# A change to a kernel

A Trainium2 kernel in raw Bass. Each change is traced through the code before it is run; then its result is given, and at the end why.

## The inputs

From the reference program:

~~~python
kernel_name = 'mk_adaln_attn_ffn_d1_seqx_r8_ec3b6a'
~~~

The reference program's inputs, by name, type and shape:

~~~text
x: float32 [8, 128, 256]
cond_2048: float32 [8, 256]
L0_cond_coupling: float32 [256, 256]
L0_cond_bias: float32 [256]
L0_attn_qkv: float32 [256, 768]
L0_attn_o_proj: float32 [256, 256]
L0_attn_gamma: float32 [256]
L0_attn_beta: float32 [256]
L0_cond2_Wq: float32 [16, 128, 8]
L0_cond2_Wk: float32 [16, 128, 8]
L0_cond2_Wv: float32 [16, 128, 8]
L0_cond2_Wo: float32 [128, 128]
L0_ffn_w_gate_up: float32 [2048, 256]
L0_ffn_w_down: float32 [256, 1024]
~~~

## The kernel

This version passes the check below. Parts that the changes do not touch are left out, as marked.

~~~python
from contextlib import ExitStack
import concourse.bass as bass
from concourse import mybir
P = 128
B, T, N = 8, 128, 256
NC = N // P
COLS = NC * B
TOK = B * T
HALF = 512
INTER = 1024
NJ = INTER // P
HEADS, DK = 16, 8
DT = 0.01
EPS_P = 0.08
ALPHA, BETA, CLAMP = 0.7, 0.8, 20.0
P_SHIFT = ALPHA / BETA
E2 = 0.5 * DT * EPS_P
LN_EPS = 1e-5
NEG = -1e30
MASKED = -3e38
STEP = [0.5 * DT, 0.5 * DT, DT, DT / 6.0]
LINEAR = [0.5 * DT, 0.5 * DT, DT, 1.0 / 3.0 + DT / 6.0]
CUBIC = [0.5 * DT / 3.0, 0.5 * DT / 3.0, DT / 3.0, DT / 18.0]
ALU = mybir.AluOpType
ACT = mybir.ActivationFunctionType
# ... lines 26 to 28 left out
AX_X = mybir.AxisListType.X
EXPONENT = 0x7F800000
def fhn_attention_ffn(nc, x_feat, x_tok, cond_feat, cond_row, coupling_t, bias, wq_t, wk_t, wv_t,
                      wo, gamma, beta, wq2_t, wk2_t, wv2_t, wo2, w_gate_up_t, w_down_t, out):
    with ExitStack() as ctx:
        def sb(name, shape, dt=F32):
            return ctx.enter_context(nc.sbuf_tensor(name, shape, dt))
        def sem(name):
            return ctx.enter_context(nc.semaphore(name))
        psum = ctx.enter_context(nc.psum_tensor("psum", [P, 8, HALF], F32))
        hid = sb("hid", [P, NJ, TOK])
        shared = hid[:, :, :].rearrange("p (a h) n -> p a (h n)", h=2)
        xf = shared[:, 0, :].rearrange("p (t c) -> p t c", c=COLS)
        qtok = shared[:, 1, :].rearrange("p (b n) -> p b n", b=B)
        xn = shared[:, 2, :].rearrange("p (b n) -> p b n", b=B)
        z = shared[:, 3, :].rearrange("p (c n) -> p c n", c=NC)
        xt = sb("xt", [P, B, N])
        cf = sb("cf", [P, COLS])
        ct = sb("ct", [P, NC, N])
        bias_sb = sb("bias_sb", [P, NC])
# ... lines 49 to 54 left out
        hm = sb("hm", [P, B, N])
        wq2 = sb("wq2", [DK, P])
        wk2 = sb("wk2", [DK, P])
        wv2 = sb("wv2", [P, P])
        wo2_sb = sb("wo2_sb", [P, P])
        wgu = sb("wgu", [P, NC, 2 * INTER])
        wd = sb("wd", [P, NJ, N])
        ident = sb("ident", [P, P])
        causal = sb("causal", [P, T])
        cmax = sb("cmax", [P, 1])
        call = sb("call", [P, 1])
        cclip = sb("cclip", [P, 1])
        cexp = sb("cexp", [P, 1])
        cinv = sb("cinv", [P, 1])
        cscaled = sb("cscaled", [P, NC, N])
        c_hi = sb("c_hi", [P, NC, N], F16)
        c_lo = sb("c_lo", [P, NC, N], F16)
        gain = sb("gain", [P, 4])
        bias_d = sb("bias_d", [P, NC])
        drive = sb("drive", [P, T + 1, COLS])
        q = sb("q", [P, 4, COLS])
        qc = sb("qc", [P, COLS])
        p1 = sb("p1", [P, COLS])
        pu = sb("pu", [P, COLS])
        ps_ = sb("ps_", [P, COLS])
        p2 = sb("p2", [P, COLS])
        p3 = sb("p3", [P, COLS])
        p4 = sb("p4", [P, COLS])
        y = sb("y", [P, 4, COLS])
        g = sb("g", [P, 4, COLS])
        bq = sb("bq", [P, COLS])
        r3 = sb("r3", [P, COLS])
        v1 = sb("v1", [P, COLS])
        v2 = sb("v2", [P, COLS])
        v3 = sb("v3", [P, COLS])
        s1 = sb("s1", [P, COLS])
        s2 = sb("s2", [P, COLS])
        u = sb("u", [P, 4, COLS])
        base = sb("base", [P, 4, COLS])
        th = sb("th", [P, COLS])
        th_hi = sb("th_hi", [P, COLS], F16)
        th_lo = sb("th_lo", [P, COLS], F16)
        sq = sb("sq", [P, 4, COLS])
        trace = sb("trace", [P, T, COLS])
        wqk = sb("wqk", [P, NC, N])
        wvo = sb("wvo", [P, NC, N])
        resid = sb("resid", [P, B, N])
        stats = sb("stats", [P, B, 6])
        mv = sb("mv", [P, B, 2])
        vare = sb("vare", [P, B])
        std = sb("std", [P, B])
        rstd = sb("rstd", [P, B])
        xnt = sb("xnt", [P, NC, TOK])
        vo = sb("vo", [P, B, N])
        sm = sb("sm", [P, B, T])
        nmax = sb("nmax", [P, B])
        ex = sb("ex", [P, B, T])
        rsum = sb("rsum", [P, B])
        rinv = sb("rinv", [P, B])
        ext = sb("ext", [P, B, T])
        x1 = sb("x1", [P, B, N])
        a2 = sb("a2", [P, P])
# ... lines 117 to 136 left out
        attn_in = sem("attn_in")
        xt_in = sem("xt_in")
        hm_in = sem("hm_in")
        w2_in = sem("w2_in")
        ffn_in = sem("ffn_in")
        zeroed = sem("zeroed")
        consts = sem("consts")
        cmax_done = sem("cmax_done")
        call_done = sem("call_done")
        cprep = sem("cprep")
        c_split = sem("c_split")
        bias_done = sem("bias_done")
        drive_done = sem("drive_done")
        gain_done = sem("gain_done")
        q_ready = [sem(f"q_ready{s}") for s in range(4)]
        clip_ready = sem("clip_ready")
        pu_ready = sem("pu_ready")
        hi_ready = [sem(f"hi_ready{s}") for s in range(4)]
        tanh_ready = [sem(f"tanh_ready{s}") for s in range(4)]
        square_ready = [sem(f"square_ready{s}") for s in range(4)]
        lo_ready = [sem(f"lo_ready{s}") for s in range(4)]
        coupled = [sem(f"coupled{s}") for s in range(4)]
        linear_ready = [sem(f"linear_ready{s}") for s in range(4)]
        cubic_ready = [sem(f"cubic_ready{s}") for s in range(4)]
        base_ready = [sem(f"base_ready{s}") for s in range(4)]
        p_ready = [sem(f"p_ready{s}") for s in range(4)]
        g_ready = sem("g_ready")
        saved = sem("saved")
        folded = sem("folded")
        folded_out = sem("folded_out")
        km_done = sem("km_done")
        tq_ready = sem("tq_ready")
        tq_copied = sem("tq_copied")
        resid_done = sem("resid_done")
        stats_done = sem("stats_done")
        mv_done = sem("mv_done")
        var_done = sem("var_done")
        std_done = sem("std_done")
        rstd_done = sem("rstd_done")
        xn_done = sem("xn_done")
        xnt_psum = sem("xnt_psum")
        xnt_dve = sem("xnt_dve")
        xnt_act = sem("xnt_act")
        z_psum = sem("z_psum")
        z_dve = sem("z_dve")
        z_act = sem("z_act")
# ... lines 183 to 219 left out
        @block.sync
        def _(sp):
            sp.dma_start(ct[:, :, :], coupling_t).then_inc(ct_in, 16)
            sp.dma_start(cf[:, :], cond_feat).then_inc(cond_in, 16)
            sp.dma_start(bias_sb[:, :], bias).then_inc(bias_in, 16)
            sp.dma_start(xf[:, :, :], x_feat).then_inc(xf_in, 16)
            for dst, src in ((wqt, wq_t), (wkt, wk_t), (wvt, wv_t), (wo_sb, wo)):
                sp.dma_start(dst[:, :, :], src).then_inc(attn_in, 16)
            for dst, src in ((gam, gamma), (bet, beta)):
                sp.dma_start(dst[:, :], src).then_inc(attn_in, 16)
            sp.dma_start(wq2[:, :], wq2_t).then_inc(w2_in, 16)
            sp.dma_start(wk2[:, :], wk2_t).then_inc(w2_in, 16)
# ... lines 232 to 241 left out
                sp.dma_start(out[b, :, :], yout[:, b, :]).then_inc(out_done, 16)
            sp.wait_ge(out_done, 16 * B)
        @block.gpsimd
        def _(pool):
            nc.gpsimd.memset(ident[:, :], 0.0).then_inc(zeroed, 1)
            nc.gpsimd.memset(causal[:, :], 0.0).then_inc(zeroed, 1)
            pool.wait_ge(cmax_done, 1)
            nc.gpsimd.partition_all_reduce(call[:, :], cmax[:, :], P,
                                           bass.bass_isa.ReduceOp.max).then_inc(call_done, 1)
            pool.wait_ge(zeroed, 2)
            nc.gpsimd.affine_select(out=ident[:, :], in_=ident[:, :], compare_op=ALU.not_equal, fill=1.0,
                                    base=0, pattern=[[-1, P]], channel_multiplier=1).then_inc(consts, 1)
            nc.gpsimd.affine_select(out=causal[:, :], in_=causal[:, :], compare_op=ALU.is_ge, fill=MASKED,
                                    base=0, pattern=[[-1, T]], channel_multiplier=1).then_inc(consts, 1)
            pool.wait_ge(hm_in, 16)
            nc.gpsimd.tensor_scalar(km[:, :, :], hm[:, :, :], -1.0, 1.0, ALU.mult, ALU.add).then_inc(km_done, 1)
            pool.wait_ge(km_done, 1)
            nc.gpsimd.tensor_scalar(km[:, :, :], km[:, :, :], NEG, 1.0, ALU.mult, ALU.mult).then_inc(km_done, 1)
            pool.sem_inc(saved, 1)
            with pool.Fori(0, T) as t:
                pool.wait_ge(clip_ready, t + 2)
                nc.gpsimd.tensor_copy(trace[:, bass.ds(t, 1), :].rearrange("p a c -> p (a c)"),
                                      qc[:, :]).then_inc(saved, 1)
            pool.wait_ge(xt_in, 16)
            for i in range(4):
                pool.wait_ge(tq_copied, i + 1)
                nc.gpsimd.tensor_tensor(resid[:, 2 * i:2 * i + 2, :], xt[:, 2 * i:2 * i + 2, :],
                                        qtok[:, 2 * i:2 * i + 2, :], ALU.add).then_inc(resid_done, 1)
        @block.scalar
        def _(act):
            act.wait_ge(xf_in, 16)
            act.wait_ge(bias_done, 2)
            for c in range(NC):
                nc.scalar.activation(drive[:, 0:T, c * B:(c + 1) * B], xf[:, :, c * B:(c + 1) * B],
                                     ACT.Identity, bias=bias_d[:, c:c + 1],
                                     scale=0.5 * DT).then_inc(drive_done, 1)
            with act.Fori(0, T) as t:
                for s in range(4):
                    act.wait_ge(q_ready[s], t + 1)
                    nc.scalar.activation(th_hi[:, :], q[:, s, :], ACT.Tanh).then_inc(hi_ready[s], 1)
                    nc.scalar.activation(th[:, :], q[:, s, :], ACT.Tanh).then_inc(tanh_ready[s], 1)
                    if s == 0:
                        act.wait_ge(clip_ready, t + 1)
                    nc.scalar.activation(sq[:, s, :], qc[:, :] if s == 0 else q[:, s, :], ACT.Square,
                                         scale=CUBIC[s] ** 0.5).then_inc(square_ready[s], 1)
            for i in range(4):
                act.wait_ge(tq_ready, i + 1)
                nc.scalar.activation(qtok[:, 2 * i:2 * i + 2, :].rearrange("p a n -> p (a n)"),
                                     psum[:, i, :], ACT.Copy).then_inc(tq_copied, 1)
            act.wait_ge(var_done, 1)
            nc.scalar.activation(std[:, :], vare[:, :], ACT.Sqrt).then_inc(std_done, 1)
            act.wait_ge(attn_in, 16 * 6)
            for i in range(2):
                act.wait_ge(xnt_psum, i + 1)
                nc.scalar.activation(xnt[:, 1, i * HALF:(i + 1) * HALF], psum[:, 6 + i, :], ACT.Identity,
                                     bias=bet[:, 1:2], scale=gam[:, 1:2]).then_inc(xnt_act, 1)
            for i in range(2):
                act.wait_ge(z_psum, 2 * i + 2)
                nc.scalar.activation(z[:, 1, i * HALF:(i + 1) * HALF], psum[:, 2 + i, :],
                                     ACT.Copy).then_inc(z_act, 1)
            for i in range(2):
                act.wait_ge(vo_psum, 2 * i + 2)
                nc.scalar.activation(vo[:, 4 * i + 2:4 * i + 4, :].rearrange("p a n -> p (a n)"),
                                     psum[:, 5 + 2 * i, :], ACT.Copy).then_inc(vo_act, 1)
            for b in range(B):
                act.wait_ge(nmax_done, b // 4 + 1)
                nc.scalar.activation(ex[:, b, :], sm[:, b, :], ACT.Exp, bias=nmax[:, b:b + 1],
                                     accum_out=rsum[:, b:b + 1]).then_inc(ex_done, 1)
            act.wait_ge(ext_psum, 2)
            nc.scalar.activation(ext[:, 4:8, :].rearrange("p a n -> p (a n)"), psum[:, 3, :],
                                 ACT.Copy).then_inc(ext_act, 1)
            for i in range(4):
                act.wait_ge(z2_psum, i + 1)
                nc.scalar.activation(z2[:, 2 * i:2 * i + 2, :].rearrange("p a n -> p (a n)"),
                                     psum[:, i, :], ACT.Copy).then_inc(z2_act, 1)
            for i in range(4):
                act.wait_ge(vo2_psum, i + 1)
                nc.scalar.activation(vo2[:, 2 * i:2 * i + 2, :, :].rearrange("p a c n -> p (a c n)"),
                                     psum[:, 4 + i, :], ACT.Copy).then_inc(vo2_act, 1)
            for b in range(B):
                act.wait_ge(nmax2_done, b + 1)
                if b >= 2:
                    act.wait_ge(ext2_psum, b - 1)
                for c in range(NC):
                    nc.scalar.activation(ex2[:, b % 2, c, :], sm2[:, b % 2, c, :], ACT.Exp,
                                         bias=nmax2[:, b, c:c + 1],
                                         accum_out=sum2[:, b, c:c + 1]).then_inc(ex2_done, 1)
            for n in range(2 * NJ):
                act.wait_ge(gu_psum, n + 1)
                if n >= 2:
                    act.wait_ge(hid_done, n - 1)
                nc.scalar.activation(sg[:, n % 2, :], psum[:, 4 + 2 * (n % 2), :], ACT.Silu).then_inc(silu_done, 1)
        @block.vector
        def _(dve):
            stt = nc.vector.scalar_tensor_tensor
            dve.wait_ge(ct_in, 16)
            nc.vector.reduce_max(cmax[:, :], ct[:, :, :].rearrange("p c n -> p (c n)"), AX_X,
                                 apply_absolute_value=True).then_inc(cmax_done, 1)
            nc.vector.memset(drive[:, T, :], 0.0).then_inc(drive_done, 1)
            dve.wait_ge(bias_in, 16)
            nc.vector.tensor_scalar(bias_d[:, :], bias_sb[:, :], -P_SHIFT, 0.5 * DT, ALU.add,
                                    ALU.mult).then_inc(bias_done, 2)
            dve.wait_ge(call_done, 1)
            nc.vector.tensor_scalar(cclip[:, :], call[:, :], 2.0 ** -100, None, ALU.max).then_inc(cprep, 1)
            dve.wait_ge(cprep, 1)
            nc.vector.tensor_scalar(cexp[:, :].bitcast(U32), cclip[:, :].bitcast(U32), EXPONENT, None,
                                    ALU.bitwise_and).then_inc(cprep, 1)
            nc.vector.tensor_scalar(cinv[:, :].bitcast(U32), cclip[:, :].bitcast(U32), EXPONENT, EXPONENT,
                                    ALU.bitwise_and, ALU.bitwise_xor).then_inc(cprep, 1)
            dve.wait_ge(cprep, 3)
            nc.vector.tensor_scalar(cscaled[:, :, :], ct[:, :, :], cinv[:, 0:1], 2.0 ** 12, ALU.mult,
                                    ALU.mult).then_inc(cprep, 1)
            for s in range(4):
                last = nc.vector.tensor_scalar(gain[:, s:s + 1], cexp[:, :], STEP[s] * 2.0 ** -13, None, ALU.mult)
                last.then_inc(gain_done, 1)
            dve.wait_ge(cprep, 4)
            nc.vector.tensor_copy(c_hi[:, :, :], cscaled[:, :, :]).then_inc(cprep, 1)
            dve.wait_ge(cprep, 5)
            nc.vector.tensor_tensor(c_lo[:, :, :], cscaled[:, :, :], c_hi[:, :, :],
                                    ALU.subtract).then_inc(c_split, 1)
            dve.wait_ge(cond_in, 16)
            nc.vector.tensor_scalar(p1[:, :], cf[:, :], -P_SHIFT, None, ALU.add)\
                .then_inc(pu_ready, 1)
            nc.vector.tensor_copy(qc[:, :], cf[:, :]).then_inc(clip_ready, 1)
            nc.vector.tensor_copy(q[:, 0, :], cf[:, :]).then_inc(q_ready[0], 1)
            dve.wait_ge(drive_done, 3)
            dve.wait_ge(clip_ready, 1)
            nc.vector.tensor_tensor(bq[:, :], qc[:, :], drive[:, 0, :], ALU.add).then_inc(linear_ready[0], 1)
            dve.wait_ge(gain_done, 4)
            def split_tanh(s, t):
                dve.wait_ge(tanh_ready[s], t + 1)
                nc.vector.tensor_tensor(th_lo[:, :], th[:, :], th_hi[:, :], ALU.subtract).then_inc(lo_ready[s], 1)
            def cubic(s, t):
                dve.wait_ge(square_ready[s], t + 1)
                stt(out=u[:, s, :], in0=sq[:, s, :], scalar=LINEAR[s], in1=(qc[:, :] if s == 0 else q[:, s, :]),
                    op0=ALU.subtract, op1=ALU.mult).then_inc(cubic_ready[s], 1)
            def add_coupling(s, t):
                dve.wait_ge(base_ready[s], t + 1)
                dve.wait_ge(coupled[s], t + 1)
                stt(out=q[:, (s + 1) % 4, :].rearrange("p (c b) -> p c b", c=NC), in0=psum[:, 0:NC, 0:B],
                    scalar=gain[:, s:s + 1], in1=base[:, s, :].rearrange("p (c b) -> p c b", c=NC),
                    op0=ALU.mult, op1=ALU.add).then_inc(q_ready[(s + 1) % 4], 1)
            with dve.Fori(0, T) as t:
                split_tanh(0, t)
                dve.wait_ge(linear_ready[0], t + 1)
                stt(out=g[:, 0, :], in0=p1[:, :], scalar=-0.5 * DT, in1=bq[:, :], op0=ALU.mult, op1=ALU.add)
                cubic(0, t)
                stt(out=y[:, 0, :], in0=p1[:, :], scalar=-BETA, in1=qc[:, :], op0=ALU.mult, op1=ALU.add)
                dve.wait_ge(cubic_ready[0], t + 1)
                nc.vector.tensor_tensor(base[:, 0, :], g[:, 0, :], u[:, 0, :], ALU.subtract)\
                    .then_inc(base_ready[0], 1)
                add_coupling(0, t)
                stt(out=r3[:, :], in0=bq[:, :], scalar=2.0, in1=qc[:, :], op0=ALU.mult, op1=ALU.subtract)
                stt(out=v1[:, :], in0=qc[:, :], scalar=-2.0, in1=bq[:, :], op0=ALU.mult, op1=ALU.add)
                stt(out=p2[:, :], in0=y[:, 0, :], scalar=E2, in1=p1[:, :], op0=ALU.mult, op1=ALU.add)
                stt(out=g[:, 1, :], in0=y[:, 0, :], scalar=-0.5 * DT * E2, in1=g[:, 0, :], op0=ALU.mult,
                    op1=ALU.add).then_inc(linear_ready[1], 1)
                split_tanh(1, t)
                dve.wait_ge(linear_ready[1], t + 1)
                stt(out=y[:, 1, :], in0=p2[:, :], scalar=-BETA, in1=q[:, 1, :], op0=ALU.mult, op1=ALU.add)
                cubic(1, t)
                nc.vector.tensor_tensor(v2[:, :], v1[:, :], q[:, 1, :], ALU.add)
                dve.wait_ge(cubic_ready[1], t + 1)
                nc.vector.tensor_tensor(base[:, 1, :], g[:, 1, :], u[:, 1, :], ALU.subtract)\
                    .then_inc(base_ready[1], 1)
                add_coupling(1, t)
                stt(out=p3[:, :], in0=y[:, 1, :], scalar=E2, in1=p1[:, :], op0=ALU.mult,
                    op1=ALU.add).then_inc(p_ready[2], 1)
                stt(out=s1[:, :], in0=y[:, 1, :], scalar=2.0, in1=y[:, 0, :], op0=ALU.mult, op1=ALU.add)
                dve.wait_ge(p_ready[2], t + 1)
                stt(out=g[:, 2, :], in0=p3[:, :], scalar=-DT, in1=r3[:, :], op0=ALU.mult,
                    op1=ALU.add).then_inc(linear_ready[2], 1)
                split_tanh(2, t)
                dve.wait_ge(linear_ready[2], t + 1)
                stt(out=y[:, 2, :], in0=p3[:, :], scalar=-BETA, in1=q[:, 2, :], op0=ALU.mult, op1=ALU.add)
                cubic(2, t)
                stt(out=v3[:, :], in0=q[:, 2, :], scalar=2.0, in1=v2[:, :], op0=ALU.mult, op1=ALU.add)
                dve.wait_ge(cubic_ready[2], t + 1)
                nc.vector.tensor_tensor(base[:, 2, :], g[:, 2, :], u[:, 2, :], ALU.subtract)\
                    .then_inc(base_ready[2], 1)
                add_coupling(2, t)
                stt(out=s2[:, :], in0=y[:, 2, :], scalar=2.0, in1=s1[:, :], op0=ALU.mult, op1=ALU.add)
                stt(out=p4[:, :], in0=y[:, 2, :], scalar=2.0 * E2, in1=p1[:, :], op0=ALU.mult,
                    op1=ALU.add).then_inc(p_ready[3], 1)
                dve.wait_ge(p_ready[3], t + 1)
                stt(out=g[:, 3, :], in0=p4[:, :], scalar=-0.5 * DT, in1=v3[:, :], op0=ALU.mult, op1=ALU.add)
                stt(out=ps_[:, :], in0=s2[:, :], scalar=DT * EPS_P / 6.0, in1=p1[:, :], op0=ALU.mult,
                    op1=ALU.add).then_inc(linear_ready[3], 1)
                split_tanh(3, t)
                dve.wait_ge(linear_ready[3], t + 1)
                stt(out=y[:, 3, :], in0=p4[:, :], scalar=-BETA, in1=q[:, 3, :], op0=ALU.mult, op1=ALU.add)
                cubic(3, t)
                dve.wait_ge(cubic_ready[3], t + 1)
                stt(out=base[:, 3, :], in0=g[:, 3, :], scalar=1.0 / 3.0, in1=u[:, 3, :], op0=ALU.mult,
                    op1=ALU.subtract).then_inc(base_ready[3], 1)
                add_coupling(3, t)
                stt(out=pu[:, :], in0=y[:, 3, :], scalar=DT * EPS_P / 6.0, in1=ps_[:, :], op0=ALU.mult,
                    op1=ALU.add).then_inc(pu_ready, 1)
                dve.wait_ge(q_ready[0], t + 2)
                dve.wait_ge(saved, t + 1)
                nc.vector.tensor_scalar(qc[:, :], q[:, 0, :], -CLAMP, CLAMP, ALU.max,
                                        ALU.min).then_inc(clip_ready, 1)
                dve.wait_ge(pu_ready, t + 2)
                nc.vector.tensor_scalar(p1[:, :], pu[:, :], -CLAMP - P_SHIFT, CLAMP - P_SHIFT, ALU.max, ALU.min)
                dve.wait_ge(clip_ready, t + 2)
                nc.vector.tensor_tensor(bq[:, :], qc[:, :],
                                        drive[:, bass.ds(t + 1, 1), :].rearrange("p a c -> p (a c)"),
                                        ALU.add).then_inc(linear_ready[0], 1)
            dve.wait_ge(folded, 1)
            nc.vector.tensor_copy(wqk[:, :, :].rearrange("p c n -> p (c n)"), psum[:, 4, :]).then_inc(folded_out, 1)
            nc.vector.tensor_copy(wvo[:, :, :].rearrange("p c n -> p (c n)"), psum[:, 5, :]).then_inc(folded_out, 1)
            nc.vector.tensor_scalar(a2[:, :], psum[:, 6, 0:P], DK ** -0.5, None, ALU.mult)
            nc.vector.tensor_copy(wvo2[:, :], psum[:, 6, P:2 * P]).then_inc(folded_out, 1)
            for b in range(B):
                dve.wait_ge(tq_copied, b // 2 + 1)
                nc.vector.bn_stats(stats[:, b, :], qtok[:, b, :]).then_inc(stats_done, 1)
            for b in range(B):
                dve.wait_ge(stats_done, b + 1)
                nc.vector.bn_aggr(mv[:, b, :], stats[:, b, :]).then_inc(mv_done, 1)
            dve.wait_ge(mv_done, B)
            nc.vector.tensor_scalar(vare[:, :], mv[:, :, 1], LN_EPS, None, ALU.add).then_inc(var_done, 1)
            dve.wait_ge(std_done, 1)
            nc.vector.reciprocal(rstd[:, :], std[:, :]).then_inc(rstd_done, 1)
            dve.wait_ge(rstd_done, 1)
            for b in range(B):
                nc.vector.tensor_scalar(xn[:, b, :], qtok[:, b, :], mv[:, b, 0:1], rstd[:, b:b + 1],
                                        ALU.subtract, ALU.mult).then_inc(xn_done, 1)
            dve.wait_ge(attn_in, 16 * 6)
            for i in range(2):
# ... lines 471 to 481 left out
            for i in range(2):
                dve.wait_ge(s_psum, i + 1)
                stt(out=sm[:, 4 * i:4 * i + 4, :], in0=psum[:, i, :].rearrange("p (a n) -> p a n", a=4),
                    scalar=float(N) ** -0.5, in1=causal[:, None, :].to_broadcast([P, 4, T]), op0=ALU.mult,
                    op1=ALU.add).then_inc(sm_done, 1)
                dve.wait_ge(sm_done, i + 1)
                nc.vector.tensor_reduce(nmax[:, 4 * i:4 * i + 4], sm[:, 4 * i:4 * i + 4, :], AX_X, ALU.max,
                                        negate=True).then_inc(nmax_done, 1)
            dve.wait_ge(ex_done, B)
# ... lines 491 to 495 left out
            for b in range(B):
                dve.wait_ge(o_psum, b // 2 + 1)
                stt(out=x1[:, b, :], in0=psum[:, 4 + b // 2, (b % 2) * N:(b % 2 + 1) * N], scalar=rinv[:, b:b + 1],
                    in1=resid[:, b, :], op0=ALU.mult, op1=ALU.add).then_inc(x1_done, 1)
            dve.wait_ge(hm_in, 16)
# ... lines 501 to 503 left out
            dve.wait_ge(km_done, 2)
            def masked_max(b):
                dve.wait_ge(s2_psum, b + 1)
                if b >= 2:
                    dve.wait_ge(ex2_done, 2 * (b - 1))
                for c in range(NC):
                    nc.vector.tensor_tensor_reduce(out=sm2[:, b % 2, c, :], in0=psum[:, b % 2, c * N:(c + 1) * N],
                                                   in1=km[:, b, :], scale=1.0, scalar=MASKED, op0=ALU.add,
                                                   op1=ALU.max, accum_out=max2[:, b, c:c + 1]).then_inc(sm2_done, 1)
                dve.wait_ge(sm2_done, 2 * (b + 1))
                nc.vector.tensor_scalar(nmax2[:, b, :], max2[:, b, :], -1.0, None, ALU.mult).then_inc(nmax2_done, 1)
            def turned(b):
                dve.wait_ge(ext2_psum, b + 1)
                nc.vector.tensor_copy(ext2[:, b % 2, :, :].rearrange("p c n -> p (c n)"),
                                      psum[:, 2, :]).then_inc(ext2_done, 1)
                nc.vector.reciprocal(inv2[:, b, :], sum2[:, b, :]).then_inc(inv2_done, 1)
                dve.wait_ge(inv2_done, b + 1)
                nc.vector.tensor_tensor(r2[:, b, :], inv2[:, b, :],
                                        cf[:, :].rearrange("p (c b) -> p b c", c=NC)[:, b, :],
                                        ALU.mult).then_inc(r2_done, 1)
            def weighed(b):
                dve.wait_ge(h_psum, b + 1)
                dve.wait_ge(r2_done, b + 1)
                nc.vector.tensor_tensor(ht[:, :, b * P:(b + 1) * P],
                                        psum[:, 3, 0:2 * P].rearrange("p (c e) -> p c e", c=NC),
                                        r2[:, b, :, None].to_broadcast([P, NC, P]), ALU.mult).then_inc(h_done, 1)
            def gated(n):
                dve.wait_ge(silu_done, n + 1)
                j, half = n % NJ, n // NJ
                nc.vector.tensor_tensor(hid[:, j, half * HALF:(half + 1) * HALF], sg[:, n % 2, :],
                                        psum[:, 5 + 2 * (n % 2), :], ALU.mult).then_inc(hid_done, 1)
            def finish(b):
                dve.wait_ge(y_psum, b // 2 + 1)
                nc.vector.tensor_tensor(yout[:, b, :], psum[:, b // 2, (b % 2) * N:(b % 2 + 1) * N],
                                        x1[:, b, :], ALU.add).then_inc(y_done, 1)
# ... lines 539 to 550 left out
        @block.tensor
        def _(pe):
            mm = nc.tensor.matmul
            pe.wait_ge(c_split, 1)
            def couple(m, part, th_part, start, stop):
                for k in range(NC):
                    last = mm(psum[:, m, 0:B], part[:, k, m * P:(m + 1) * P], th_part[:, k * B:(k + 1) * B],
                              start=(start and k == 0), stop=(stop and k == NC - 1))
                return last
            with pe.Fori(0, T) as t:
                for s in range(4):
                    pe.wait_ge(hi_ready[s], t + 1)
                    for m in range(NC):
                        couple(m, c_hi, th_hi, True, False)
                        couple(m, c_lo, th_hi, False, False)
                    pe.wait_ge(lo_ready[s], t + 1)
                    for m in range(NC):
                        last = couple(m, c_hi, th_lo, False, True)
                    last.then_inc(coupled[s], 1)
            pe.wait_ge(consts, 1)
            pe.wait_ge(saved, T + 1)
            pe.wait_ge(q_ready[0], T + 1)
            for b in range(B):
                for c in range(NC):
# ... lines 575 to 638 left out
            for b in range(B):
# ... lines 640 to 642 left out
                if b % 2:
                    last.then_inc(vo2_psum, 1)
            def scores2(b):
                if b == 0:
                    pe.wait_ge(z2_act, 4)
                else:
                    pe.wait_ge(sm2_done, max(2 * (b - 1), 0))
                pe.wait_ge(x1h_done, b + 1)
                for c in range(NC):
                    last = mm(psum[:, b % 2, c * N:(c + 1) * N], z2[:, b, c * P:(c + 1) * P], x1h[:, b, :],
                              start=True, stop=True)
                last.then_inc(s2_psum, 1)
            def turn2(b):
                pe.wait_ge(ex2_done, 2 * b + 2)
                if b >= 1:
                    pe.wait_ge(ext2_done, b)
                for c in range(NC):
                    for k in range(NC):
                        last = nc.tensor.transpose(psum[:, 2, k * N + c * P:k * N + (c + 1) * P],
                                                   ex2[:, b % 2, c, k * P:(k + 1) * P], ident[:, :])
                last.then_inc(ext2_psum, 1)
            def weigh2(b):
                pe.wait_ge(ext2_done, b + 1)
                if b == 0:
                    pe.wait_ge(vo2_act, 4)
                else:
                    pe.wait_ge(h_done, b)
                for c in range(NC):
                    for k in range(NC):
                        last = mm(psum[:, 3, c * P:(c + 1) * P], ext2[:, b % 2, k, c * P:(c + 1) * P],
                                  vo2[:, b, k, :], start=(k == 0), stop=(k == NC - 1))
                last.then_inc(h_psum, 1)
# ... lines 675 to 702 left out
def kernel(x, cond_2048, L0_cond_coupling, L0_cond_bias, L0_attn_qkv, L0_attn_o_proj, L0_attn_gamma,
# ... lines 704 to 706 left out
    from concourse.bass_utils import run_bass_kernel_spmd
    def chunks(a):
        a = np.asarray(a)
        a = a.reshape(a.shape[0] // P, P, *a.shape[1:])
        return np.ascontiguousarray(np.moveaxis(a, 0, 1))
    x = np.asarray(x)
    cond = np.asarray(cond_2048)
    qkv = np.asarray(L0_attn_qkv)
    arrays = {
        "x_feat": np.ascontiguousarray(x.reshape(B, T, NC, P).transpose(3, 1, 2, 0).reshape(P, T, COLS)),
        "x_tok": np.ascontiguousarray(x.transpose(1, 0, 2)),
        "cond_feat": np.ascontiguousarray(cond.reshape(B, NC, P).transpose(2, 1, 0).reshape(P, COLS)),
        "cond_row": np.ascontiguousarray(cond.reshape(B * N)),
        "coupling_t": chunks(np.asarray(L0_cond_coupling).T),
# ... lines 721 to 735 left out
    args = [nc.dram_tensor(f"in_{k}", a.shape, mybir.dt.from_np(a.dtype), kind="ExternalInput").ap()
            for k, a in arrays.items()]
    out = nc.dram_tensor("out_y", (B, T, N), F32, kind="ExternalOutput").ap()
    fhn_attention_ffn(nc, *args, out)
    result = run_bass_kernel_spmd(nc, [{f"in_{k}": a for k, a in arrays.items()}], core_ids=[0])
    return result.results[0]["out_y"]
~~~

## The check

Each version is built for the chip and then run in the instruction-level simulator with its race detector on. The run must end, and the outputs must be finite and agree with the reference within bounds. A version can fail by a data race, a semaphore race, a deadlock, NaN or inf, wrong values, a read of memory that it has not written, or a refusal by the build. The simulator fills memory that was never written with NaN and refuses most reads of bytes that still belong to an earlier tile.

## Change 1, to the kernel above

~~~diff
--- before.py
+++ after.py
@@ -71,7 +71,7 @@
         c_lo = sb("c_lo", [P, NC, N], F16)
         gain = sb("gain", [P, 4])
         bias_d = sb("bias_d", [P, NC])
-        drive = sb("drive", [P, T + 1, COLS])
+        drive = sb("drive", [P, T, COLS])
         q = sb("q", [P, 4, COLS])
         qc = sb("qc", [P, COLS])
         p1 = sb("p1", [P, COLS])
@@ -83,6 +83,9 @@
         y = sb("y", [P, 4, COLS])
         g = sb("g", [P, 4, COLS])
         bq = sb("bq", [P, COLS])
+        gp = sb("gp", [P, COLS])
+        w = sb("w", [P, 4, COLS])
+        drive_now = sb("drive_now", [P, COLS])
         r3 = sb("r3", [P, COLS])
         v1 = sb("v1", [P, COLS])
         v2 = sb("v2", [P, COLS])
@@ -91,10 +94,9 @@
         s2 = sb("s2", [P, COLS])
         u = sb("u", [P, 4, COLS])
         base = sb("base", [P, 4, COLS])
-        th = sb("th", [P, COLS])
+        th = psum[:, 2, 0:COLS]
         th_hi = sb("th_hi", [P, COLS], F16)
         th_lo = sb("th_lo", [P, COLS], F16)
-        sq = sb("sq", [P, 4, COLS])
         trace = sb("trace", [P, T, COLS])
         wqk = sb("wqk", [P, NC, N])
         wvo = sb("wvo", [P, NC, N])
@@ -153,14 +155,16 @@
         pu_ready = sem("pu_ready")
         hi_ready = [sem(f"hi_ready{s}") for s in range(4)]
         tanh_ready = [sem(f"tanh_ready{s}") for s in range(4)]
-        square_ready = [sem(f"square_ready{s}") for s in range(4)]
         lo_ready = [sem(f"lo_ready{s}") for s in range(4)]
         coupled = [sem(f"coupled{s}") for s in range(4)]
-        linear_ready = [sem(f"linear_ready{s}") for s in range(4)]
-        cubic_ready = [sem(f"cubic_ready{s}") for s in range(4)]
+        w_ready = [sem(f"w_ready{s}") for s in range(4)]
+        u_ready = [sem(f"u_ready{s}") for s in range(4)]
         base_ready = [sem(f"base_ready{s}") for s in range(4)]
         p_ready = [sem(f"p_ready{s}") for s in range(4)]
-        g_ready = sem("g_ready")
+        gp_ready = sem("gp_ready")
+        s_ready = sem("s_ready")
+        bq_ready = sem("bq_ready")
+        drive_fed = sem("drive_fed")
         saved = sem("saved")
         folded = sem("folded")
         folded_out = sem("folded_out")
@@ -258,7 +262,11 @@
             pool.wait_ge(km_done, 1)
             nc.gpsimd.tensor_scalar(km[:, :, :], km[:, :, :], NEG, 1.0, ALU.mult, ALU.mult).then_inc(km_done, 1)
             pool.sem_inc(saved, 1)
+            pool.wait_ge(drive_done, 2)
             with pool.Fori(0, T) as t:
+                pool.wait_ge(bq_ready, t + 1)
+                nc.gpsimd.tensor_copy(drive_now[:, :], drive[:, bass.ds(t, 1), :].rearrange("p a c -> p (a c)"))\
+                    .then_inc(drive_fed, 1)
                 pool.wait_ge(clip_ready, t + 2)
                 nc.gpsimd.tensor_copy(trace[:, bass.ds(t, 1), :].rearrange("p a c -> p (a c)"),
                                       qc[:, :]).then_inc(saved, 1)
@@ -279,11 +287,7 @@
                 for s in range(4):
                     act.wait_ge(q_ready[s], t + 1)
                     nc.scalar.activation(th_hi[:, :], q[:, s, :], ACT.Tanh).then_inc(hi_ready[s], 1)
-                    nc.scalar.activation(th[:, :], q[:, s, :], ACT.Tanh).then_inc(tanh_ready[s], 1)
-                    if s == 0:
-                        act.wait_ge(clip_ready, t + 1)
-                    nc.scalar.activation(sq[:, s, :], qc[:, :] if s == 0 else q[:, s, :], ACT.Square,
-                                         scale=CUBIC[s] ** 0.5).then_inc(square_ready[s], 1)
+                    nc.scalar.activation(th, q[:, s, :], ACT.Tanh).then_inc(tanh_ready[s], 1)
             for i in range(4):
                 act.wait_ge(tq_ready, i + 1)
                 nc.scalar.activation(qtok[:, 2 * i:2 * i + 2, :].rearrange("p a n -> p (a n)"),
@@ -337,7 +341,6 @@
             dve.wait_ge(ct_in, 16)
             nc.vector.reduce_max(cmax[:, :], ct[:, :, :].rearrange("p c n -> p (c n)"), AX_X,
                                  apply_absolute_value=True).then_inc(cmax_done, 1)
-            nc.vector.memset(drive[:, T, :], 0.0).then_inc(drive_done, 1)
             dve.wait_ge(bias_in, 16)
             nc.vector.tensor_scalar(bias_d[:, :], bias_sb[:, :], -P_SHIFT, 0.5 * DT, ALU.add,
                                     ALU.mult).then_inc(bias_done, 2)
@@ -360,93 +363,98 @@
             nc.vector.tensor_tensor(c_lo[:, :, :], cscaled[:, :, :], c_hi[:, :, :],
                                     ALU.subtract).then_inc(c_split, 1)
             dve.wait_ge(cond_in, 16)
-            nc.vector.tensor_scalar(p1[:, :], cf[:, :], -P_SHIFT, None, ALU.add)\
-                .then_inc(pu_ready, 1)
+            nc.vector.tensor_scalar(p1[:, :], cf[:, :], -P_SHIFT, None, ALU.add).then_inc(p_ready[0], 1)
             nc.vector.tensor_copy(qc[:, :], cf[:, :]).then_inc(clip_ready, 1)
+            dve.sem_inc(pu_ready, 1)
             nc.vector.tensor_copy(q[:, 0, :], cf[:, :]).then_inc(q_ready[0], 1)
-            dve.wait_ge(drive_done, 3)
-            dve.wait_ge(clip_ready, 1)
-            nc.vector.tensor_tensor(bq[:, :], qc[:, :], drive[:, 0, :], ALU.add).then_inc(linear_ready[0], 1)
+            dve.sem_inc(bq_ready, 1)
             dve.wait_ge(gain_done, 4)
+            dve.wait_ge(drive_fed, 1)
+            def axpy(dst, a, scalar, b, op1=ALU.add):
+                return stt(out=dst, in0=a, scalar=scalar, in1=b, op0=ALU.mult, op1=op1)
+            def square(s, qs):
+                return stt(out=w[:, s, :], in0=qs, scalar=CUBIC[s], in1=qs, op0=ALU.mult,
+                           op1=ALU.mult).then_inc(w_ready[s], 1)
+            def cubic(s, qs, t):
+                dve.wait_ge(w_ready[s], t + 1)
+                stt(out=u[:, s, :], in0=w[:, s, :], scalar=LINEAR[s], in1=qs, op0=ALU.subtract,
+                    op1=ALU.mult).then_inc(u_ready[s], 1)
             def split_tanh(s, t):
                 dve.wait_ge(tanh_ready[s], t + 1)
-                nc.vector.tensor_tensor(th_lo[:, :], th[:, :], th_hi[:, :], ALU.subtract).then_inc(lo_ready[s], 1)
-            def cubic(s, t):
-                dve.wait_ge(square_ready[s], t + 1)
-                stt(out=u[:, s, :], in0=sq[:, s, :], scalar=LINEAR[s], in1=(qc[:, :] if s == 0 else q[:, s, :]),
-                    op0=ALU.subtract, op1=ALU.mult).then_inc(cubic_ready[s], 1)
+                nc.vector.tensor_tensor(th_lo[:, :], th, th_hi[:, :], ALU.subtract).then_inc(lo_ready[s], 1)
+            def sum_base(s, t):
+                dve.wait_ge(u_ready[s], t + 1)
+                axpy(base[:, s, :], g[:, s, :], 1.0 / 3.0 if s == 3 else 1.0, u[:, s, :],
+                     ALU.subtract).then_inc(base_ready[s], 1)
             def add_coupling(s, t):
-                dve.wait_ge(base_ready[s], t + 1)
                 dve.wait_ge(coupled[s], t + 1)
                 stt(out=q[:, (s + 1) % 4, :].rearrange("p (c b) -> p c b", c=NC), in0=psum[:, 0:NC, 0:B],
                     scalar=gain[:, s:s + 1], in1=base[:, s, :].rearrange("p (c b) -> p c b", c=NC),
                     op0=ALU.mult, op1=ALU.add).then_inc(q_ready[(s + 1) % 4], 1)
+            def stage_one_inputs(t):
+                dve.wait_ge(p_ready[0], t + 1)
+                axpy(gp[:, :], p1[:, :], -0.5 * DT, drive_now[:, :]).then_inc(gp_ready, 1)
+                dve.wait_ge(clip_ready, t + 1)
+                square(0, qc[:, :])
+                dve.wait_ge(gp_ready, t + 1)
+                nc.vector.tensor_tensor(g[:, 0, :], gp[:, :], qc[:, :], ALU.add)
             with dve.Fori(0, T) as t:
+                stage_one_inputs(t)
                 split_tanh(0, t)
-                dve.wait_ge(linear_ready[0], t + 1)
-                stt(out=g[:, 0, :], in0=p1[:, :], scalar=-0.5 * DT, in1=bq[:, :], op0=ALU.mult, op1=ALU.add)
-                cubic(0, t)
-                stt(out=y[:, 0, :], in0=p1[:, :], scalar=-BETA, in1=qc[:, :], op0=ALU.mult, op1=ALU.add)
-                dve.wait_ge(cubic_ready[0], t + 1)
-                nc.vector.tensor_tensor(base[:, 0, :], g[:, 0, :], u[:, 0, :], ALU.subtract)\
-                    .then_inc(base_ready[0], 1)
+                cubic(0, qc[:, :], t)
+                axpy(y[:, 0, :], p1[:, :], -BETA, qc[:, :])
+                sum_base(0, t)
+                dve.wait_ge(base_ready[0], t + 1)
+                nc.vector.tensor_tensor(bq[:, :], qc[:, :], drive_now[:, :], ALU.add).then_inc(bq_ready, 1)
                 add_coupling(0, t)
-                stt(out=r3[:, :], in0=bq[:, :], scalar=2.0, in1=qc[:, :], op0=ALU.mult, op1=ALU.subtract)
-                stt(out=v1[:, :], in0=qc[:, :], scalar=-2.0, in1=bq[:, :], op0=ALU.mult, op1=ALU.add)
-                stt(out=p2[:, :], in0=y[:, 0, :], scalar=E2, in1=p1[:, :], op0=ALU.mult, op1=ALU.add)
-                stt(out=g[:, 1, :], in0=y[:, 0, :], scalar=-0.5 * DT * E2, in1=g[:, 0, :], op0=ALU.mult,
-                    op1=ALU.add).then_inc(linear_ready[1], 1)
+                axpy(p2[:, :], y[:, 0, :], E2, p1[:, :])
+                dve.wait_ge(q_ready[1], t + 1)
+                square(1, q[:, 1, :])
+                axpy(g[:, 1, :], y[:, 0, :], -0.5 * DT * E2, g[:, 0, :])
+                axpy(v1[:, :], qc[:, :], -2.0, bq[:, :])
+                cubic(1, q[:, 1, :], t)
                 split_tanh(1, t)
-                dve.wait_ge(linear_ready[1], t + 1)
-                stt(out=y[:, 1, :], in0=p2[:, :], scalar=-BETA, in1=q[:, 1, :], op0=ALU.mult, op1=ALU.add)
-                cubic(1, t)
+                axpy(y[:, 1, :], p2[:, :], -BETA, q[:, 1, :])
+                sum_base(1, t)
+                axpy(r3[:, :], bq[:, :], 2.0, qc[:, :], ALU.subtract)
+                dve.wait_ge(base_ready[1], t + 1)
                 nc.vector.tensor_tensor(v2[:, :], v1[:, :], q[:, 1, :], ALU.add)
-                dve.wait_ge(cubic_ready[1], t + 1)
-                nc.vector.tensor_tensor(base[:, 1, :], g[:, 1, :], u[:, 1, :], ALU.subtract)\
-                    .then_inc(base_ready[1], 1)
                 add_coupling(1, t)
-                stt(out=p3[:, :], in0=y[:, 1, :], scalar=E2, in1=p1[:, :], op0=ALU.mult,
-                    op1=ALU.add).then_inc(p_ready[2], 1)
-                stt(out=s1[:, :], in0=y[:, 1, :], scalar=2.0, in1=y[:, 0, :], op0=ALU.mult, op1=ALU.add)
+                axpy(p3[:, :], y[:, 1, :], E2, p1[:, :]).then_inc(p_ready[2], 1)
+                dve.wait_ge(q_ready[2], t + 1)
+                square(2, q[:, 2, :])
+                axpy(s1[:, :], y[:, 1, :], 2.0, y[:, 0, :])
                 dve.wait_ge(p_ready[2], t + 1)
-                stt(out=g[:, 2, :], in0=p3[:, :], scalar=-DT, in1=r3[:, :], op0=ALU.mult,
-                    op1=ALU.add).then_inc(linear_ready[2], 1)
+                axpy(g[:, 2, :], p3[:, :], -DT, r3[:, :])
+                cubic(2, q[:, 2, :], t)
                 split_tanh(2, t)
-                dve.wait_ge(linear_ready[2], t + 1)
-                stt(out=y[:, 2, :], in0=p3[:, :], scalar=-BETA, in1=q[:, 2, :], op0=ALU.mult, op1=ALU.add)
-                cubic(2, t)
-                stt(out=v3[:, :], in0=q[:, 2, :], scalar=2.0, in1=v2[:, :], op0=ALU.mult, op1=ALU.add)
-                dve.wait_ge(cubic_ready[2], t + 1)
-                nc.vector.tensor_tensor(base[:, 2, :], g[:, 2, :], u[:, 2, :], ALU.subtract)\
-                    .then_inc(base_ready[2], 1)
+                axpy(y[:, 2, :], p3[:, :], -BETA, q[:, 2, :])
+                sum_base(2, t)
+                dve.wait_ge(base_ready[2], t + 1)
+                axpy(v3[:, :], q[:, 2, :], 2.0, v2[:, :])
                 add_coupling(2, t)
-                stt(out=s2[:, :], in0=y[:, 2, :], scalar=2.0, in1=s1[:, :], op0=ALU.mult, op1=ALU.add)
-                stt(out=p4[:, :], in0=y[:, 2, :], scalar=2.0 * E2, in1=p1[:, :], op0=ALU.mult,
-                    op1=ALU.add).then_inc(p_ready[3], 1)
+                axpy(s2[:, :], y[:, 2, :], 2.0, s1[:, :]).then_inc(s_ready, 1)
+                axpy(p4[:, :], y[:, 2, :], 2.0 * E2, p1[:, :]).then_inc(p_ready[3], 1)
+                dve.wait_ge(q_ready[3], t + 1)
+                square(3, q[:, 3, :])
+                dve.wait_ge(s_ready, t + 1)
+                axpy(ps_[:, :], s2[:, :], DT * EPS_P / 6.0, p1[:, :])
                 dve.wait_ge(p_ready[3], t + 1)
-                stt(out=g[:, 3, :], in0=p4[:, :], scalar=-0.5 * DT, in1=v3[:, :], op0=ALU.mult, op1=ALU.add)
-                stt(out=ps_[:, :], in0=s2[:, :], scalar=DT * EPS_P / 6.0, in1=p1[:, :], op0=ALU.mult,
-                    op1=ALU.add).then_inc(linear_ready[3], 1)
+                axpy(g[:, 3, :], p4[:, :], -0.5 * DT, v3[:, :])
+                cubic(3, q[:, 3, :], t)
                 split_tanh(3, t)
-                dve.wait_ge(linear_ready[3], t + 1)
-                stt(out=y[:, 3, :], in0=p4[:, :], scalar=-BETA, in1=q[:, 3, :], op0=ALU.mult, op1=ALU.add)
-                cubic(3, t)
-                dve.wait_ge(cubic_ready[3], t + 1)
-                stt(out=base[:, 3, :], in0=g[:, 3, :], scalar=1.0 / 3.0, in1=u[:, 3, :], op0=ALU.mult,
-                    op1=ALU.subtract).then_inc(base_ready[3], 1)
+                dve.wait_ge(saved, t + 1)
+                axpy(y[:, 3, :], p4[:, :], -BETA, q[:, 3, :])
+                sum_base(3, t)
+                dve.wait_ge(base_ready[3], t + 1)
+                axpy(pu[:, :], y[:, 3, :], DT * EPS_P / 6.0, ps_[:, :]).then_inc(pu_ready, 1)
                 add_coupling(3, t)
-                stt(out=pu[:, :], in0=y[:, 3, :], scalar=DT * EPS_P / 6.0, in1=ps_[:, :], op0=ALU.mult,
-                    op1=ALU.add).then_inc(pu_ready, 1)
+                dve.wait_ge(pu_ready, t + 2)
+                nc.vector.tensor_scalar(p1[:, :], pu[:, :], -CLAMP - P_SHIFT, CLAMP - P_SHIFT, ALU.max,
+                                        ALU.min).then_inc(p_ready[0], 1)
                 dve.wait_ge(q_ready[0], t + 2)
-                dve.wait_ge(saved, t + 1)
                 nc.vector.tensor_scalar(qc[:, :], q[:, 0, :], -CLAMP, CLAMP, ALU.max,
                                         ALU.min).then_inc(clip_ready, 1)
-                dve.wait_ge(pu_ready, t + 2)
-                nc.vector.tensor_scalar(p1[:, :], pu[:, :], -CLAMP - P_SHIFT, CLAMP - P_SHIFT, ALU.max, ALU.min)
-                dve.wait_ge(clip_ready, t + 2)
-                nc.vector.tensor_tensor(bq[:, :], qc[:, :],
-                                        drive[:, bass.ds(t + 1, 1), :].rearrange("p a c -> p (a c)"),
-                                        ALU.add).then_inc(linear_ready[0], 1)
             dve.wait_ge(folded, 1)
             nc.vector.tensor_copy(wqk[:, :, :].rearrange("p c n -> p (c n)"), psum[:, 4, :]).then_inc(folded_out, 1)
             nc.vector.tensor_copy(wvo[:, :, :].rearrange("p c n -> p (c n)"), psum[:, 5, :]).then_inc(folded_out, 1)
~~~

### Trace

**1. Hunks in order.**
- `drive` loses row T. `gp`, `w` and `drive_now` are added.
- `th` becomes `psum[:, 2, 0:COLS]` (bank 2, 64 bytes), and `sq` goes.
- Semaphores: `square_ready`, `linear_ready`, `cubic_ready` and `g_ready` go. `w_ready`, `u_ready`, `gp_ready`, `s_ready`, `bq_ready` and `drive_fed` come.
- Pool: waits `drive_done` 2 before the loop. Each trip waits `bq_ready`, copies a `drive` row to `drive_now`, and increments `drive_fed`.
- Scalar: the Square activations go, and the second Tanh writes PSUM.
- Vector prelude: the `drive[:, T, :]` memset and the first `bq` go. `sem_inc(pu_ready)`, `sem_inc(bq_ready)` and a wait on `drive_fed` come.
- Vector loop: rewritten with `square`, `cubic`, `sum_base` and `stage_one_inputs`. `p1` is now clipped before `qc`.

**2. Space and names.** Per partition, `drive` frees 64 bytes, `th` 64 and `sq` 256. `gp` and `drive_now` take 64 each and `w` takes 256. The net is zero. No printed remaining line names a removed semaphore or `sq`.

**3. Is `th` in PSUM legal and free of collisions?** Scalar writes fp32 and Vector reads it. The Trainium skill's PSUM page allows 4-byte writes from ScalarE, and VectorE may take one PSUM input; `th_hi` in SBUF is the other. On bank 2, Scalar writes for stage s after `q_ready[s]`, and Vector reads after `tanh_ready[s]`. The next Scalar write waits on `q_ready[s+1]`, which follows `coupled[s]`, which follows `lo_ready[s]`, which is incremented by the Vector read itself. `couple` writes banks 0 and 1 only. After the loop, PE waits `q_ready[0]` at T+1, past the last read of `th`. The access is ordered on both sides.

**4. `drive_done` count.** Scalar increments it once per c, so NC = 2 gives 2. Pool waits 2, and the old wait of 3 went away with its memset. Pool reads rows 0 to 127, all written by `drive[:, 0:T, ...]`. In bounds and initialised.

**5. Does trip 0 start?** The Vector prelude sets `p_ready[0]`=1, `clip_ready`=1, `pu_ready`=1, `q_ready[0]`=1 and `bq_ready`=1, then waits `drive_fed` ≥ 1. Pool waits `drive_done` 2 and `bq_ready` 1, copies row 0 and makes `drive_fed` 1. Pool's earlier waits (`cmax_done`, `zeroed`, `hm_in`, `km_done`) need nothing after this Vector wait. Trip 0 begins with row 0 in `drive_now`, correctly ordered.

**6. Vector dependences inside a trip.** The vector page warns that the drain does not make a same-engine read after write safe, so each needs a wait.
- `g0` reads `gp` after `gp_ready`. `cubic(0)` waits `w_ready[0]`. `sum_base(0)` waits `u_ready[0]`, whose producer is later in the queue than `g0`.
- `p2` and `g1` read `y0` after `base_ready[0]`. `v1` reads `bq` after `q_ready[1]`, incremented by a later instruction than `bq`.
- `y1` reads `p2` after `w_ready[1]`, whose square follows `p2`. `v2` reads `v1` after `base_ready[1]`.
- `g2` has `p_ready[2]`, and `r3` precedes `add_coupling(1)`, whose `q_ready[2]` is awaited.
- `ps_` waits `s_ready`, `g3` waits `p_ready[3]`, and `pu` reads `y3` after `base_ready[3]`.
- `p1` waits `pu_ready` t+2, and `qc` waits `q_ready[0]` t+2.

`add_coupling` lost its own `base_ready` wait, but each call has `dve.wait_ge(base_ready[s], t + 1)` before it. These are covered by completion semaphores.

**7. `qc` against the trace copy.** `saved` starts at 1 and reaches t+1 after Pool trip t−1. Vector waits `saved` ≥ t+1 before `y3`, thus before rewriting `qc`. The copy for trip t waits `clip_ready` t+2. Closed.

**8. Who orders `drive_now` from trip 1 on?** The writer is Pool:

`pool.wait_ge(bq_ready, t + 1)` then `tensor_copy(drive_now[:, :], drive[:, bass.ds(t, 1), :]...)` with `.then_inc(drive_fed, 1)`.

The readers are Vector: `axpy(gp[:, :], p1[:, :], -0.5 * DT, drive_now[:, :])` and the `bq` sum.

The direction from read to overwrite: Pool trip 1 needs `bq_ready` 2, incremented by the trip 0 `bq` sum. That sum comes after trip 0's `gp`, and Vector completes in order, so both old reads are done. This direction holds.

The direction from write to read: the Vector loop never waits on `drive_fed`. The only wait is `dve.wait_ge(drive_fed, 1)`, before the loop. Could another Pool semaphore stand in? Values at the trip 0 to 1 boundary:
- Pool trip 0, after its copy of row 0, blocks on `clip_ready` 2, incremented by the last Vector instruction of trip 0.
- That increment also releases Vector trip 1, whose first wait is `p_ready[0]` ≥ 2, already met by the earlier `p1` clip. `gp` therefore may issue and read `drive_now` at once, even before the `qc` clip ends.
- Pool meanwhile must run the trace copy, loop, pass `bq_ready` 2, then copy row 1 and make `drive_fed` 2.

**9. Does `saved` cover it?** In trip 1 Vector waits `saved` ≥ 2, the trace copy of Pool trip 0. That copy precedes the row 1 copy, and the wait sits after both reads of `drive_now`. It orders nothing here. Signals from Scalar and PE (`tanh_ready`, `coupled`) derive from Vector and each other, never from Pool. So Pool's write of row 1 and Vector's `gp` read are unordered; the `bq` read is unordered in the same way.

**10. Middle and last trips.** At t = 64, Pool's write of row 64 starts only after `clip_ready` 65, from the end of Vector trip 63, while Vector trip 64 reads under `p_ready[0]` 65. At t = 127 the same. Every trip from 1 to 127 has the fault, on any timing. Since `gp` is released no later than Pool, it probably takes the previous row, so values would suffer too, but the unordered pair itself comes first.

**11. Semaphores and termination.** `bq_ready` takes a sequencer increment, then one per trip. The trip 0 increment comes after the prelude wait on `drive_fed`, which needs Pool to have passed `bq_ready` 1. No wait is ambiguous there. Pool's last trip waits `clip_ready` 129, which Vector reaches (1 + 128). No cycle appears.

**12. Weighing.** Build, space, PSUM placement and trip 0 hold. The first fault met is the trip 1 read of `drive_now` with no wait for Pool's copy, certain on every schedule for the race detector. Wrong values would only follow from it. Lines left out are after or before this loop and cannot add a wait inside it. A data race on `drive_now` is expected.

Verdict before the run: it fails with a data race (chance of passing: 3 in 100).

### Result

The version failed with a data race.

~~~text
RaceCondition: Single-core race (core 0)
WRITE(drive_now) without proper synchronization with prior op READ(drive_now) which is DVE instruction #59, but this WRITE is only synchronized with DVE instructions through #58.
Prior Instruction I-350 : DVE TensorScalarPtr wait:S[p_ready0]>=R[DVE_tmp_347] out=[dt.float32@gp_set:[[16, 128], [1, 16]]] in=[dt.float32@p1_set:[[16, 128], [1, 16]], -0.005, dt.float32@drive_now_set:[[16, 128], [1, 16]]] op0=AluOpType.mult reverse0=False op1=AluOpType.add reverse1=False apply_transpose=False is_tensor_scalar_addr=False is_scalar_tensor_tensor=True is_tensor_tensor_scan=False negate_second_output=False  update:S[gp_ready]++1
Current Instruction I-129 :  PL TensorCopy out=[dt.float32@drive_now_set:[[16, 128], [1, 16]]] in=[dt.float32@drive_set:R[Pool_tmp_134][[2048, 128], [1, 16]]]  update:S[drive_fed]++1
~~~

## Trying a fix

Step 8 found it. Vector #58 is trip 0's `qc` clip, whose `clip_ready` releases Pool; #59 (I-350) is trip 1's `gp` read of `drive_now`, already issued when Pool's row 1 copy (I-129) writes. Each trip needs a `drive_fed` wait before `gp`, which also covers `bq`.

~~~diff
--- before.py
+++ after.py
@@ -393,4 +393,5 @@
                     op0=ALU.mult, op1=ALU.add).then_inc(q_ready[(s + 1) % 4], 1)
             def stage_one_inputs(t):
+                dve.wait_ge(drive_fed, t + 1)
                 dve.wait_ge(p_ready[0], t + 1)
                 axpy(gp[:, :], p1[:, :], -0.5 * DT, drive_now[:, :]).then_inc(gp_ready, 1)
~~~

Trip t now reads `drive_now` only after Pool's copy of row t. Pool's next copy still waits for `bq_ready` t + 2, after both reads. No cycle forms: copy t needs `bq_ready` t + 1 and `clip_ready` t + 1, both supplied by Vector trip t − 1 or the prelude. `drive_fed` ends at 128, matching the last wait. The remaining risk is a fault in the rewritten arithmetic that the race hid; the printed dependences look covered. Chance of passing: 92 in 100.

The patched version passed the check.

The run confirms that the wait on `drive_fed` at t + 1 cures the fault with values within bounds; the patched version was not run on a chip. From trip 1 on, `gp` now stands behind Pool's `trace` copy and row copy, both released by the `qc` clip. Pool could instead copy the next row right after the `bq` sum, ahead of its `clip_ready` wait, in every trip but the last, since `drive` has no row T. The prelude wait for 1 is now redundant.

## Why change 1 failed

The rule, from the message: a write must be synchronized with the earlier read of the same bytes. Here the missing wait is also the one that should let the read see its row. Before the change Vector read each row of `drive` directly; after `drive_done` reached 3, nothing in the printed loop wrote `drive`, so no handshake per trip was needed.

A run on a chip could be harmed: the overview page says engines synchronize only through semaphores, so `gp` could use a stale row (not run).

The trace in hindsight. The forecast was right, with the right pair; step 8 decided it. Step 10's estimate, that `gp` probably takes the previous row, fits the message, which has the read before the write.

One phrase in step 8 is false: "That increment also releases Vector trip 1". The `clip_ready` increment does not; `gp` waits on `p_ready[0]` ≥ 2, and the `clip_ready` wait stands after `gp`. The same sentence then names the right wait.

Step 9 on the `bq` read agrees with the code but is not named by the message; the patched version orders it too, since `bq` follows the new wait in the same queue.

To carry over. When an engine inside a loop feeds a single buffer to another engine, check that two orders hold in every trip, each by a wait of its own or through a chain of other waits: the read after its fill, and the next fill after the last read. A fill wait placed once before the loop covers only the first trip.
